# A change to a kernel

A Trainium2 kernel in raw Bass. Each change is traced through the code before it is run; then its result is given, and at the end why.

## The inputs

From the reference program:

~~~python
kernel_name = 'mk_adaln_ffn_d1_seqx_r4_737d5c'
~~~

The reference program's inputs, by name, type and shape:

~~~text
x: float32 [8, 256, 512]
cond_2048: float32 [8, 512]
L0_cond_W_emb: float32 [512, 1024]
L0_cond_b_emb: float32 [1024]
L0_cond_g_norm: float32 [512]
L0_cond_W_qkv: float32 [512, 1536]
L0_cond_g_q: float32 [32]
L0_cond_g_k: float32 [32]
L0_cond_W_out: float32 [512, 512]
L0_ffn_down_w: float32 [512, 256]
L0_ffn_down_b: float32 [256]
L0_ffn_up_w: float32 [256, 512]
L0_ffn_up_b: float32 [512]
L0_ffn_router_w: float32 [512, 8]
L0_ffn_router_b: float32 [8]
L0_ffn_shared_w1: float32 [256, 256]
L0_ffn_shared_b1: float32 [256]
L0_ffn_shared_w2: float32 [256, 256]
L0_ffn_shared_b2: float32 [256]
L0_ffn_core_w: float32 [512, 512]
L0_ffn_core_b: float32 [512]
L0_ffn_e0_w1: float32 [256, 256]
L0_ffn_e0_b1: float32 [256]
L0_ffn_e0_w2: float32 [256, 256]
L0_ffn_e0_b2: float32 [256]
L0_ffn_e1_w1: float32 [256, 512]
L0_ffn_e1_b1: float32 [512]
L0_ffn_e1_w2: float32 [512, 256]
L0_ffn_e1_b2: float32 [256]
L0_ffn_e2_w1: float32 [256, 768]
L0_ffn_e2_b1: float32 [768]
L0_ffn_e2_w2: float32 [768, 256]
L0_ffn_e2_b2: float32 [256]
L0_ffn_e3_w1: float32 [256, 1024]
L0_ffn_e3_b1: float32 [1024]
L0_ffn_e3_w2: float32 [1024, 256]
L0_ffn_e3_b2: float32 [256]
L0_ffn_e4_w1: float32 [256, 256]
L0_ffn_e4_b1: float32 [256]
L0_ffn_e4_w2: float32 [256, 256]
L0_ffn_e4_b2: float32 [256]
L0_ffn_e5_w1: float32 [256, 512]
L0_ffn_e5_b1: float32 [512]
L0_ffn_e5_w2: float32 [512, 256]
L0_ffn_e5_b2: float32 [256]
L0_ffn_e6_w1: float32 [256, 768]
L0_ffn_e6_b1: float32 [768]
L0_ffn_e6_w2: float32 [768, 256]
L0_ffn_e6_b2: float32 [256]
L0_ffn_e7_w1: float32 [256, 1024]
L0_ffn_e7_b1: float32 [1024]
L0_ffn_e7_w2: float32 [1024, 256]
L0_ffn_e7_b2: float32 [256]
~~~

## The kernel

This version passes the check below. Parts that the changes do not touch are left out, as marked.

~~~python
from contextlib import ExitStack
import concourse.bass as bass
from concourse import mybir
ALU = mybir.AluOpType
ACT = mybir.ActivationFunctionType
AX = mybir.AxisListType
F32 = mybir.dt.float32
F32R = mybir.dt.float32r
BF16 = mybir.dt.bfloat16
I32 = mybir.dt.int32
U32 = mybir.dt.uint32
P = 128
HID = [256, 512, 768, 1024, 256, 512, 768, 1024]
HEADS = 16
EPS = 1e-6
COST_LAMBDA = 1e-7
SHARED_SCALE = 0.1
class Sem:
    def __init__(self, sem):
        self.sem, self.count = sem, 0
    def inc(self, ins, by=1):
        ins.then_inc(self.sem, by)
        self.count += by
        return self.count
def adaln_moe_program(nc, a, out):
    x, cond = a["x"], a["cond"]
    NB, SEQ, D = x.shape
    L = a["up_w"].shape[0]
    E = len(HID)
    NT = NB * SEQ // P
    TB = SEQ // P
    KC = D // P
    LC = L // P
    DH = D // HEADS
    HG = 4
    LAG = 6
    NG = HEADS // HG
    BLK = 256
    HB = BLK // P
    NBK = [h // BLK for h in HID]
    B0 = [sum(NBK[:e]) for e in range(E + 1)]
    NEB = B0[E]
    MAXB = max(NBK)
    ST = 2 * P
    REGION = NB * SEQ + ST + 1
    FRONT = NB // 2
    MAXT = 2 * NB * SEQ // ST + E
    RING = 12
    UNIT = 512
    VW = DH + 1
    PVW = 96
    QW = 3 * DH
# ... lines 53 to 55 left out
    slots_dram = nc.dram_tensor("slots_scratch", [E * REGION, L], F32).ap()
    y_dram = nc.dram_tensor("y_scratch", [(MAXT + 1) * ST, L], F32).ap()
    ght_dram = nc.dram_tensor("ght_scratch", [P, NB, 2, LC * SEQ], F32).ap()
    NHALF = 2 * (NEB + 2)
    split_dram = nc.dram_tensor("split_scratch", [P, NHALF, 2, UNIT], F32).ap()
    with ExitStack() as top:
        def sbt(name, shape, dt=F32, ctx=top):
            return ctx.enter_context(nc.sbuf_tensor(name, shape, dt))
        def sem(name):
            return top.enter_context(nc.semaphore(name))
        bank = {n: top.enter_context(nc.psum_tensor("ps_" + n, [P, 512], F32))
# ... lines 67 to 79 left out
        KX = 2 * E + 1
        b1_col = sbt("b1_col", [P, NEB * HB])
        sb1_col = sbt("sb1_col", [P, HB])
        before = sbt("before", [P, P], BF16)
# ... lines 84 to 88 left out
        EARLY = 6
        SHARED_SLOT = EARLY - 1
        early = sbt("early", [P, EARLY * 4 * LC * BLK], F32R)
        ring_early = early[:].rearrange("p (r w s n) -> p r w s n", r=EARLY, w=2, s=2)
        d_misc, d_ws, d_early, d_we = sem("d_misc"), sem("d_ws"), sem("d_early"), [sem(f"d_we{e}") for e in range(E)]
        MISC = 2
        QB = 2
        xt_or_ght = sbt("xt_or_ght", [P, 2 * KC * SEQ], F32R)
        d_gh = [sem("d_gh0"), sem("d_gh1")]
        def load_gh(eng, buf, q):
            for s in range(2):
                eng.dma_start(buf[:, s, :].rearrange("p (b n) -> p b n", b=QB).bitcast(F32),
                              ght_dram[:, q * QB:(q + 1) * QB, s, :]).then_inc(d_gh[q % 2], 16)
        ght_early = xt_or_ght[:].rearrange("p (s n) -> p s n", s=2)
        def load_slot(eng, ring_slot, k, done):
            eng.dma_start(ring_slot.rearrange("p w s n -> p (w s n)").bitcast(F32),
                          split_dram[:, 2 * k + 2:2 * k + 4, :, :].rearrange("p w s n -> p (w s n)")).then_inc(done, 16)
        def expert_of(k):
            return next(e for e in range(E) if B0[e] <= k < B0[e + 1])
        v_step = Sem(sem("v_step"))
        v_chosen, e_rank, v_slot, d_slots = sem("v_chosen"), sem("e_rank"), sem("v_slot"), sem("d_slots")
        def ranks(pe, b, to):
            pe.wait_ge(v_chosen, b + 1)
            for t in range(TB):
                o = to[:, t * E:(t + 1) * E]
                pe.matmul(o, before[:], chosen[:, t, :], start=True, stop=False)
                mm = pe.matmul(o, ones[:], chosen_sum[:, t, :], start=False, stop=True)
            mm.then_inc(e_rank, 1)
        def place(dve, b, ranks_at):
            def step(ins):
                dve.wait_ge(v_step.sem, v_step.inc(ins))
# ... lines 120 to 128 left out
        def scatter(pool, b):
            pool.wait_ge(v_slot, b + 1)
            for t in range(TB):
                for k in range(2):
                    i = b * TB + t
                    pool.indirect_dma_start(
                        out=slots_dram, out_offset=bass.IndirectOffsetOnAxis(ap=slot_idx[:, k, i:i + 1], axis=0),
                        in_=gh_tok[:, t, :], in_offset=None, bounds_check=E * REGION - 1,
                        oob_is_err=True).then_inc(d_slots, 16)
        with ExitStack() as ph:
            def sb(name, shape, dt=F32):
                return sbt(name, shape, dt, ph)
            def pair(name, shape):
                return sb(name + "_hi", shape, F32R), sb(name + "_lo", shape, F32R)
            w_qkv = [early[:, i * KC * 3 * D:(i + 1) * KC * 3 * D].rearrange("p (c n) -> p c n", c=KC) for i in range(2)]
            assert 2 * KC * 3 * D == EARLY * 4 * LC * BLK
            w_out = pair("w_out", [P, KC, D])
            w_core = pair("w_core", [P, KC, D])
            LE = L + E
# ... lines 148 to 195 left out
            def stack_free(eng, b, h):
                eng.wait_ge(v_Tlo, NG * b + h // HG + 1)
                if h >= 8:
                    eng.wait_ge(e_ST, HEADS * b + h - 8 + 1)
                elif b >= 1:
                    eng.wait_ge(e_ST, HEADS * b)
                    if h >= HG:
                        eng.wait_ge(e_down, TB * b)
            def by_feature(g, part):
                pieces = group_T[:, g % 2, :].rearrange("p (i n) -> p i n", i=4)
                return pieces[:, 0:4:3, :] if part else pieces[:, 1:3, :]
            def stack_of(h):
                return stacks[0:QW, h % 8, :]
# ... lines 209 to 239 left out
            HALF_STEPS = [(10, 13)] + [(1, 3, 5, 8, 10, 13, 15)] * (NB - 2) + [()]
            ZERO_STEPS = (0, 3, 6, 9, 12)
            ZEROS = len(ZERO_STEPS) + 1
# ... lines 243 to 247 left out
            def x_split(b):
                return 2 * (KC + b)
            def half_buf(u):
                return passage[:, 2 * (u % 2):2 * (u % 2) + 2, :]
            def wait_halves(eng, b):
                n = sum(len(steps) for steps in HALF_STEPS[:b + 1])
                if HALF_STEPS[b]:
                    eng.wait_ge(d_split[0], 16 * ((n + 1) // 2))
                    eng.wait_ge(d_split[1], 16 * (n // 2))
# ... lines 257 to 264 left out
            NPART = len(parts)
            T_STEPS = tuple(HG * (g - 1) for g in range(2, NG))
            down_bank = b_a[0], b_pv
            def chunk_bank(b, n):
                return (b_mm, b_pv, b_t[0], b_a[0], b_s[0], b_s[1])[n] if b == 0 else b_mm
            def stage_of(n):
                return stage[n]
            W_QKV_PARTS, W_OUT_PARTS, W_CORE_PARTS, W_DOWN_PARTS = KC, KC + 1, KC + 2, KC + 3
            block = ph.enter_context(nc.Block())
            SMALL = 2
            ROWS = 4
            P_IDENT, P_ZEROS, P_CONSTS, P_VONES, P_EYE = 2, 3, 7, 9, 9 + KC
            E_CONDT, E_ADA, E_ADAT = 1, 1 + KC, 2 + KC
            V_CONDT, V_AFFINE, V_GAINS = 1, 2, 3
            @block.sync
            def _(sp):
                def load_emb(c):
                    sp.dma_start(emb_stage[c], a["w_emb"].rearrange("(c p) n -> p c n", p=P)[:, c, :]).then_inc(d_wemb[c], 16)
                def load_small():
                    sp.dma_start(bemb_col[:], a["b_emb"]).then_inc(d_small, 16)
                    sp.dma_start(gnorm_col[:], a["g_norm"]).then_inc(d_small, 16)
                def load_rows():
                    sp.dma_start(gqk[:], a["g_q"].partition_broadcast(P)).then_inc(d_rows, 16)
                    sp.dma_start(gk_b[:], a["g_k"].partition_broadcast(P)).then_inc(d_rows, 16)
                    sp.dma_start(down_bias[:], a["down_b"].partition_broadcast(P)).then_inc(d_rows, 16)
                    sp.dma_start(router_bias[:], a["router_b"].partition_broadcast(P)).then_inc(d_rows, 16)
                def load_part(n):
                    src, _, size = parts[n]
                    if n >= KC:
                        sp.wait_ge(v_wsplit.sem, (1, 3, 4)[n - KC])
                    dst = stage_of(n)[:, 0:size]
                    if len(src.shape) == 3:
                        dst = dst.rearrange("p (c n) -> p c n", c=KC)
                    sp.dma_start(dst, src).then_inc(d_w[n % KC], 16)
                def load_x(b):
                    sp.dma_start(resid[:, b * TB:(b + 1) * TB, :], xt_dram[:, b * TB:(b + 1) * TB, :]).then_inc(d_x[b % 4], 16)
# ... lines 301 to 316 left out
                def load_half(u):
                    if u >= 2:
                        sp.wait_ge(p_half, u - 1)
                    sp.dma_start(half_src[:, u % 2, :], halves[u]).then_inc(d_half[u % 2], 16)
                def store_half(u):
                    sp.wait_ge(p_half, u + 1)
                    sp.dma_start(split_dram[:, u, :, :], half_buf(u).bitcast(F32)).then_inc(d_split[u % 2], 16)
                def build_stack(b, h):
                    stack_free(sp, b, h)
                    g, j = h // HG, h % HG
                    pieces = group_T[j * DH:(j + 1) * DH, g % 2, :].rearrange("p (i n) -> p i n", i=4).bitcast(F32)
                    for r in range(2):
                        sp.dma_start(stacks[r * DH:(r + 1) * DH, h % 8, :].rearrange("p (a n) -> p a n", a=2).bitcast(F32),
                                     pieces[:, r:r + 3:2, :]).then_inc(d_stack[h % 8], 16)
                def store_ght(b):
                    sp.wait_ge(v_ghT, b + 1)
                    sp.dma_start(ght_dram[:, b, :, :], half_split[:].bitcast(F32)).then_inc(d_ght, 16)
# ... lines 334 to 340 left out
                def fill_zeros(i):
                    n = (MAXT + 1) * ST // P // len(ZERO_STEPS)
                    assert n * P * len(ZERO_STEPS) == (MAXT + 1) * ST
                    sp.dma_start(y_dram.rearrange("(n p) d -> p n d", p=P)[:, i * n:(i + 1) * n, :],
                                 gh_tok[:, 0, :].unsqueeze(1).to_broadcast([P, n, L])).then_inc(d_yzero, 16)
                def fill_zero_rows():
                    sp.dma_start(slots_dram.rearrange("(e r) d -> e r d", r=REGION)[:, 0, :], gh_tok[0:E, 0, :]).then_inc(d_yzero, 16)
                for h in range(2 * HG):
                    build_stack(0, h)
                for b in range(NB):
                    for s in range(HEADS + LAG):
# ... lines 352 to 367 left out
                        if b == NB - 1 and s == HEADS - 2:
# ... lines 369 to 372 left out
                            load_slot(sp, ring_early[:, SHARED_SLOT], -1, d_ws)
                            for k in range(EARLY - 1):
                                load_slot(sp, ring_early[:, k], k, d_early)
                    if b + 1 < NB:
# ... lines 377 to 399 left out
                def bias(i):
                    pool.tensor_tensor(resid[:, i, :], resid[:, i, :], bias_out[:, 0, :], ALU.add).then_inc(p_bias, 1)
                def between(b, n):
                    if n == 0 and b == 0:
                        pool.wait_ge(d_bias, 32)
                        pool.tensor_tensor(bias_out[:, 0, :], bias_out[:, 0, :], bias_out[:, 1, :], ALU.add).then_inc(p_bias, 1)
                        pool.wait_ge(p_bias, 1)
                    if n < TB:
                        pool.wait_ge(v_xs, TB * (b + 1))
                        pool.wait_ge(a_ssx, TB * (b + 1))
                        bias(b * TB + n)
# ... lines 411 to 427 left out
                def half_lo(u):
                    pool.wait_ge(a_half, u + 1)
                    pool.tensor_tensor(half_buf(u)[:, 1, :], half_src[:, u % 2, :], half_buf(u)[:, 0, :].bitcast(F32),
                                       ALU.subtract).then_inc(p_half, 1)
# ... lines 432 to 445 left out
                def row_squares(b):
                    act.wait_ge(d_x[b % 4], 16 * (b // 4 + 1))
                    for t in range(TB):
                        i = b * TB + t
                        if i >= 2:
                            act.wait_ge(a_ssx, i - 1)
                        act.activation(junk[:, i % 2, :], resid[:, i, :], ACT.Square,
                                       accum_out=ssx[:, i:i + 1]).then_inc(a_ssx, 1)
                def split_hi(n):
                    act.wait_ge(d_w[n % KC], 16 * (n // KC + 1))
                    if n == W_QKV_PARTS:
                        act.wait_ge(p_const, P_EYE)
                    _, (hi, _), size = parts[n]
                    a_wsplit.inc(act.activation(hi, stage_of(n)[:, 0:size], ACT.Copy))
                def x_affine(b):
                    for c in range(KC):
                        src = (b_t[1], b_a[1])[c // 2][:, (c % 2) * SEQ:(c % 2 + 1) * SEQ]
                        if c % 2 == 0:
                            act.wait_ge(e_xT, 2 * b + c // 2 + 1)
                        if c == 0:
                            act.wait_ge(e_xT, 2 * b + 2)
                        act.activation(xs[:, c * SEQ:(c + 1) * SEQ], src, ACT.Identity,
                                       bias=aff_shift[:, c, b:b + 1], scale=aff_scale[:, c, b:b + 1]).then_inc(a_xaff, 1)
                def select_heads(b):
                    if b >= 1:
                        act.wait_ge(e_core, TB * b)
                    r0 = 1 if b >= 1 else 0
                    act.activation(stacks[QW:QW + HG, r0 * HG:2 * HG, SEQ:2 * SEQ].rearrange("p (r j) n -> p r j n", j=HG),
                                   ident[QW:QW + HG, QW:QW + HG].unsqueeze(1).unsqueeze(3).to_broadcast([HG, 2 - r0, HG, SEQ]),
                                   ACT.Copy).then_inc(a_sel, 1)
                def copy_chunk(b, n):
                    act.wait_ge(e_qkv, 6 * b + n + 1)
                    src = chunk_bank(b, n)
                    if n < 4:
                        act.activation(qkraw[:, b % 2, n, :], src[:], ACT.Copy).then_inc(a_mm, 1)
                    else:
                        act.activation(v_tok[:, n - 4, :, 0:DH], src[:].rearrange("p (h d) -> p h d", d=DH),
                                       ACT.Copy).then_inc(a_mm, 1)
                def squares(n):
                    if n >= 2:
                        act.wait_ge(v_ss, n - 1)
                    act.wait_ge(e_qkv, n + 1)
                    act.activation(sq[:, n % 2, :], chunk_bank(0, n)[:], ACT.Square).then_inc(a_sq, 1)
                def T_hi(b, g):
                    act.wait_ge(e_T, NG * b + g + 1)
                    if b >= 1 or g >= 2:
                        act.wait_ge(e_S, HEADS * b + HG * (g - 1))
                    act.activation(by_feature(g, 0), b_t[0][:].rearrange("p (a n) -> p a n", a=2), ACT.Copy).then_inc(a_Thi, 1)
                def build_high(b, h):
                    stack_free(act, b, h)
                    j = h % HG
                    act.dma_start(stacks[2 * DH:QW, h % 8, :].bitcast(F32),
                                  group_T[j * DH:(j + 1) * DH, h // HG % 2, SEQ:3 * SEQ].bitcast(F32)).then_inc(d_stack[h % 8], 16)
                def load_table(func):
                    if a_table.count:
                        act.wait_ge(a_table.sem, a_table.count)
                    a_table.inc(act.activation(table_in[:], ident[0:1, 0:1], func))
                def exp(b, h):
                    act.wait_ge(e_ST, HEADS * b + h + 1)
                    act.activation(att[:, h % 4, :], b_a[h % 2][:], ACT.Exp).then_inc(a_exp, 1)
                def half_hi(u):
                    act.wait_ge(d_half[u % 2], 16 * (u // 2 + 1))
                    if u >= 2:
                        act.wait_ge(d_split[u % 2], 16 * (u // 2))
                    act.activation(half_buf(u)[:, 0, :], half_src[:, u % 2, :], ACT.Copy).then_inc(a_half, 1)
# ... lines 511 to 603 left out
            def _(dve):
                def step(ins):
                    dve.wait_ge(v_step.sem, v_step.inc(ins))
                def rsqrt(dst, tmp, src, mean_over):
                    step(dve.tensor_scalar(src, src, 1.0 / mean_over, EPS, ALU.mult, ALU.add))
                    step(dve.tensor_single_scalar(tmp.bitcast(I32), src.bitcast(I32), 1, ALU.logical_shift_right))
                    step(dve.tensor_scalar(dst.bitcast(I32), tmp.bitcast(I32), -1, 0x5F3759DF, ALU.mult, ALU.add))
                    for _ in range(3):
                        newton(dst, tmp, src)
                def newton(dst, tmp, src):
                    step(dve.tensor_tensor(tmp, dst, dst, ALU.mult))
                    step(dve.scalar_tensor_tensor(out=tmp, in0=tmp, scalar=-0.5, in1=src, op0=ALU.mult, op1=ALU.mult))
                    step(dve.scalar_tensor_tensor(out=dst, in0=tmp, scalar=1.5, in1=dst, op0=ALU.add, op1=ALU.mult))
                def rsqrt_part(part, dst, tmp, src, mean_over):
                    if part > 0:
                        newton(dst, tmp, src)
                    else:
                        step(dve.tensor_scalar(src, src, 1.0 / mean_over, EPS, ALU.mult, ALU.add))
                        step(dve.tensor_single_scalar(tmp.bitcast(I32), src.bitcast(I32), 1, ALU.logical_shift_right))
                        step(dve.tensor_scalar(dst.bitcast(I32), tmp.bitcast(I32), -1, 0x5F3759DF, ALU.mult, ALU.add))
                def split_lo(n):
                    dve.wait_ge(a_wsplit.sem, n + 1)
                    _, (hi, lo), size = parts[n]
                    v_wsplit.inc(dve.tensor_tensor(lo, stage_of(n)[:, 0:size], hi.bitcast(F32), ALU.subtract))
                def split_lo_piece(n, i, pieces):
                    dve.wait_ge(a_wsplit.sem, n + 1)
                    _, (hi, lo), size = parts[n]
                    at = slice(i * size // pieces, (i + 1) * size // pieces)
                    ins = dve.tensor_tensor(lo[:, at], stage_of(n)[:, at], hi[:, at].bitcast(F32), ALU.subtract)
                    if i == pieces - 1:
                        v_wsplit.inc(ins)
                def scale_x(b):
                    for t in range(TB):
                        i = b * TB + t
                        dve.tensor_scalar(xs[:, t * D:(t + 1) * D], resid[:, i, :], rx[:, i:i + 1], None,
                                          ALU.mult).then_inc(v_xs, 1)
                def split_x_chunk(c):
                    dve.wait_ge(a_xaff, c + 1)
                    hi, lo = (w[:, c, :] for w in xt)
                    dve.tensor_copy(hi, xs[:, c * SEQ:(c + 1) * SEQ]).then_inc(v_xT, 1)
                    dve.wait_ge(v_xT, 2 * c + 1)
                    dve.tensor_tensor(lo, xs[:, c * SEQ:(c + 1) * SEQ], hi.bitcast(F32), ALU.subtract).then_inc(v_xT, 1)
                def split_x(b):
                    dve.wait_ge(a_xaff, KC * (b + 1))
                    hi, lo = (w.rearrange("p c s -> p (c s)") for w in xt)
                    dve.tensor_copy(hi, xs[:]).then_inc(v_xT, 1)
                    dve.wait_ge(v_xT, x_split(b) - 1)
                    dve.tensor_tensor(lo, xs[:], hi.bitcast(F32), ALU.subtract).then_inc(v_xT, 1)
                def sum_squares(b, n):
                    if b == 0:
                        dve.wait_ge(a_sq, n + 1)
                    else:
                        dve.wait_ge(p_sq, 4 * (b - 1) + n + 1)
                    dve.tensor_reduce(ss[:, n, :], sq[:, n % 2, :].rearrange("p (h d) -> p h d", d=DH),
                                      AX.X, ALU.add).then_inc(v_ss, 1)
                def head_norms(b):
                    dve.wait_ge(v_ss, 4 * (b + 1))
                    if b == 0:
                        dve.wait_ge(a_mm, 4)
                    flat = lambda t: t[:].rearrange("p n h -> p (n h)")
                    rsqrt(flat(rs), rs_b[:], flat(ss), DH)
                    dve.wait_ge(p_gq, 2 * (b + 1))
                def normalise(b, ns, heads=slice(0, HEADS)):
                    for n in ns:
                        q = qkraw[:, b % 2, n, :].rearrange("p (h d) -> p h d", d=DH)[:, heads, :]
                        dve.tensor_tensor(q, q, rs[:, n, heads].unsqueeze(2).to_broadcast([P, heads.stop - heads.start, DH]),
                                          ALU.mult).then_inc(v_qn, 1)
                def T_lo(b, g):
                    dve.wait_ge(a_Thi, NG * b + g + 1)
                    dve.tensor_tensor(by_feature(g, 1), b_t[0][:].rearrange("p (a n) -> p a n", a=2),
                                      by_feature(g, 0).bitcast(F32), ALU.subtract).then_inc(v_Tlo, 1)
                def choose(b):
                    tiles = slice(b * TB, (b + 1) * TB)
                    dve.wait_ge(v_logits, TB * (b + 1))
                    for t in range(TB):
                        ins = dve.max(top8[:, t, :], logits[:, b * TB + t, :])
                        v_step.inc(ins)
                    dve.wait_ge(v_step.sem, v_step.count)
# ... lines 682 to 697 left out
                def norm(b, g):
                    dve.wait_ge(e_PV, NG * b + g + 1)
                    pv = b_pv[:].rearrange("p (t n) -> p t n", t=TB)[:, :, 0:HG * VW].rearrange("p t (j w) -> p t j w", w=VW)
                    dve.reciprocal(rden[:], pv[:, :, :, DH]).then_inc(v_rden, 1)
                    dve.wait_ge(v_rden, NG * b + g + 1)
                    for t in range(TB):
                        o = o_tok[:, t, g * HG * DH:(g + 1) * HG * DH].rearrange("p (j d) -> p j d", d=DH)
                        dve.tensor_tensor(o, pv[:, t, :, 0:DH], rden[:, t, :].unsqueeze(2).to_broadcast([P, HG, DH]),
                                          ALU.mult).then_inc(v_norm, 1)
                def row_max(b, h):
                    dve.wait_ge(e_S, HEADS * b + h + 1)
                    dve.tensor_reduce(rowmax[:, (h // HG) % 2, :, h % HG], b_s[h % 2][:].rearrange("p (t k) -> p t k", t=TB),
                                      AX.X, ALU.max).then_inc(v_max, 1)
                dve.wait_ge(e_ada, E_CONDT)
                dve.tensor_copy(condT[:], b_s[0][:, 0:KC * NB].rearrange("p (c b) -> p c b", b=NB)).then_inc(v_ada, 1)
# ... lines 713 to 827 left out
            def _(pe):
                def three(out_ap, lhs, rhs, first, last):
                    pe.matmul(out_ap, lhs[0], rhs[0], start=first, stop=False)
                    pe.matmul(out_ap, lhs[0], rhs[1], start=False, stop=False)
                    return pe.matmul(out_ap, lhs[1], rhs[0], start=False, stop=last)
# ... lines 833 to 844 left out
                CHUNKS = [(0, 0), (0, 1), (1, 0), (1, 1), (0, 2), (1, 2)]
# ... lines 846 to 886 left out
                def max_T(b, g):
                    pe.wait_ge(v_max, HEADS * b + HG * (g + 1))
                    if g == 0:
                        pe.wait_ge(a_xaff, KC * min(b + 2, NB))
                    else:
                        pe.wait_ge(v_mrow, 2 * (NG * b + g))
                    for t in range(TB):
                        mm = pe.transpose(b_t[1][0:HG, t * P:(t + 1) * P], rowmax[:, g % 2, t, :], ident[:])
                    mm.then_inc(e_mT, 1)
                def scores_T(b, h):
# ... lines 897 to 903 left out
                    else:
                        if b >= 1:
                            pe.wait_ge(v_ghT, b)
                        pe.wait_ge(a_xaff, KC * min(b + 2, NB))
                    st = stacks[0:QW + HG, h % 8, :]
                    for k in range(TB):
# ... lines 910 to 942 left out
                def feat(w, c):
                    return w[:, c // 2, (c % 2) * SEQ:(c % 2 + 1) * SEQ]
                def y_T(b):
                    pe.wait_ge(v_oT, 2 * (b + 1))
                    if b == 0:
                        pe.wait_ge(v_wsplit.sem, W_OUT_PARTS)
                    for f in range(KC):
                        for c in range(KC):
                            mm = three(b_s[f // 2][:, (f % 2) * SEQ:(f % 2 + 1) * SEQ],
                                       [w[:, c, f * P:(f + 1) * P] for w in w_out], [feat(w, c) for w in oT],
                                       c == 0, c == KC - 1)
                        if f % 2 == 1:
                            mm.then_inc(e_yT, 1)
# ... lines 956 to 968 left out
                def core(b, t):
                    if t == 0:
                        pe.wait_ge(a_gyhi, 2 * (b + 1))
                        pe.wait_ge(v_gylo, 2 * (b + 1))
                    for c in range(KC):
                        mm = three(b_s[t][:], [feat(w, c)[:, t * P:(t + 1) * P] for w in gyT],
                                   [w[:, c, :] for w in w_core], c == 0, c == KC - 1)
                    mm.then_inc(e_core, 1)
                def gh_T(b):
                    pe.wait_ge(a_gh, TB * (b + 1))
                    pe.wait_ge(v_logits, TB * (b + 1))
                    for c in range(LC):
                        for t in range(TB):
                            mm = pe.transpose(b_a[0][:, c * SEQ + t * P:c * SEQ + (t + 1) * P], gh_tok[:, t, c * P:(c + 1) * P], ident[:])
                    mm.then_inc(e_ghT, 1)
# ... lines 984 to 998 left out
                pe.wait_ge(v_adarow, 1)
                for f in range(2 * KC):
                    mm = pe.transpose(b_s[1][:, f * NB:(f + 1) * NB], ada_row[:, f * P:(f + 1) * P], ident[0:NB, 0:NB])
                mm.then_inc(e_ada, 1)
                for c in range(KC):
                    for n in range(4):
                        qkv(0, n, c)
                x_T(1)
                for n in range(4, 6):
                    for c in range(KC):
                        qkv(0, n, c)
                qk_T(0, 0)
                for b in range(NB):
                    for s in range(HEADS + LAG + 1):
                        if s < HEADS and b + 1 < NB:
                            qkv(b + 1, s // HG, s % HG)
                        if b == 0 and s == 0:
                            qk_T(0, 1)
                        if s in T_STEPS:
                            qk_T(b, s // HG + 1)
                        if s == HEADS + 1:
                            max_T(b, NG - 1)
                        if LAG <= s < HEADS + LAG:
                            scores_T(b, s - LAG)
                        if 1 <= s <= HEADS:
                            scores(b, s - 1)
                        if s > LAG:
                            values(b, s - LAG - 1)
                        if HG < s < HEADS and s % HG == 1:
                            max_T(b, s // HG - 1)
                    o_T(b)
                    if b >= 1:
                        ranks(pe, b - 1, b_pv)
                    if b + 1 < NB:
                        for c in range(1, KC):
                            qkv(b + 1, 4, c)
                    y_T(b)
                    if b + 1 < NB:
                        for c in range(KC):
                            qkv(b + 1, 5, c)
                        qk_T(b + 1, 0)
                    if b + 2 < NB:
                        x_T(b + 2)
                    down(b)
                    if b + 1 < NB:
                        qk_T(b + 1, 1)
                    core(b, 0)
                    gh_T(b)
                    core(b, 1)
        with ExitStack() as ph:
            def sb(name, shape, dt=F32):
                return sbt(name, shape, dt, ph)
            def pair(name, shape):
                return sb(name + "_hi", shape, F32R), sb(name + "_lo", shape, F32R)
            acc = sb("acc", [P, NT, L])
            ring_late = sb("ring_late", [P, RING - EARLY, 2, 2, LC * BLK], F32R)
            def ring_slot(r):
                return ring_early[:, r] if r < EARLY else ring_late[:, r - EARLY]
            ght_late = sb("ght_late", [P, 2, QB * LC * SEQ], F32R)
            ght_buf = ght_early, ght_late[:]
            hid_f = sb("hid_f", [P, 2, HB, ST])
            hid = pair("hid", [P, 2, HB, ST])
            x_slots = gh_tok
            assert ST == TB * P
            xT = pair("x_T", [P, LC * ST])
            y_slots = sb("y_slots", [P, 2, L])
            w_up_t = sb("w_up", [P, LC, 2, D], F32R)
            w_up = w_up_t[:, :, 0, :], w_up_t[:, :, 1, :]
            count_i = sb("count_i", [P, E], I32)
            tiles_f = sb("tiles_f", [P, E])
            first_f = sb("first_f", [P, E + 1])
            row_f = sb("row_f", [P, 3, E])
            route_i = sb("route_i", [P, 3, E + 1], I32)
            y_rows = sb("y_rows", [P, 2, NT])
            y_idx = sb("y_idx", [P, 2, NT], U32)
            picked = sb("picked2", [P, 2, NT, E])
            ex = sb("ex", [P, NT, E])
            gate = sb("gate", [P, 2, NT])
            gate_by_row = sb("gate_by_row", [P, 2, NT])
            is_lower = sb("is_lower", [P, 4, NT])
            zz = sb("zz", [P, 4, NT])
            gx = sb("gx", [P, NT, KX])
            corr_rhs = sb("corr_rhs", [KX, L])
            table_of, told = sb("table_of", [1, 1]), sb("told", [1, E])
            accT = pair("accT", [P, 2, LC * P])
            YR, YL = 8, 4
            LOWER_SLOT, UPPER_SLOT, SHARED_AGAIN = 8, 10, 11
            assert NEB + LOWER_SLOT >= 2 * RING + B0[E - 1] - NEB and B0[E - 1] % RING < LOWER_SLOT and NEB % RING <= LOWER_SLOT
            y_lower = ring_late[:, LOWER_SLOT - EARLY:LOWER_SLOT - EARLY + 2].bitcast(F32).rearrange("p r w s (i l) -> p (r w s i) l", l=L)
            y_upper = ring_late[:, UPPER_SLOT - EARLY].bitcast(F32).rearrange("p w s (i l) -> p (w s i) l", l=L)
            gxT = sb("gxT", [KX, NT * P])
            assert LC * BLK == D == UNIT
            d_out = sem("d_out")
            d_pad, d_xs, d_y, d_m = sem("d_pad"), sem("d_xs"), sem("d_y"), sem("d_m")
            d_lower, d_ws_again, s_lower, s_stored = [sem(f"d_lower{g}") for g in range(NT // YL)], sem("d_ws_again"), sem("s_lower"), sem("s_stored")
            d_gh_again, p_by_row = sem("d_gh_again"), Sem(sem("p_by_row"))
            d_got = [sem(f"d_got{r}") for r in range(YR)]
            pk, vk = Sem(sem("pk")), Sem(sem("vk"))
            v_tiles, v_rows, v_idx = sem("v_tiles"), sem("v_rows"), sem("v_idx")
            v_gate, a_gate, v_gates = sem("v_gate"), sem("a_gate"), sem("v_gates")
            e_h, a_gelu, v_hhi, v_hlo = sem("e_h"), sem("a_gelu"), sem("v_hhi"), sem("v_hlo")
            e_y, a_y, a_table = sem("e_y"), sem("a_y"), sem("a_table2")
            e_x, a_xhi, v_xlo = sem("e_x"), sem("a_xhi"), sem("v_xlo")
            d_up, d_corr, a_expert = sem("d_up"), sem("d_corr"), sem("a_expert")
            e_count, v_count = sem("e_count"), sem("v_count")
            e_gxT, v_gxT, e_corr, v_sum = sem("e_gxT"), sem("v_gxT"), sem("e_corr"), sem("v_sum")
            e_aT, a_ahi, v_alo, e_up, v_up = sem("e_aT"), sem("a_ahi"), sem("v_alo"), sem("e_up"), sem("v_up")
            h_bank = ((bank["mm"], bank["pv"]), (bank["t0"], bank["t1"]))
            y_bank = ((bank["s0"], bank["s1"]), (bank["a0"], bank["a1"]))
            x_bank = bank["a1"]
            rank_bank, count_bank = y_bank[1]
            H0, Y0, PER_TILE = FRONT * HB, FRONT * 2, MAXB * HB
            def event(T, k, hb):
                return T * PER_TILE + (H0 + k * HB + hb + 1)
            def step_of(nb, k, hb):
                return 1 + (MAXB - nb) * HB if (k, hb) == (nb - 1, HB - 1) else 1
            def first_tiles(eng, first, upto):
                if not first:
                    eng.wait_ge(v_tiles, 1)
                    first.append(0)
                while len(first) <= upto:
                    e = len(first)
                    first.append(eng.value_load(route_i[0:1, 0, e:e + 1], min_val=e, max_val=MAXT - E + e))
            def rows(dram, first):
                return dram[bass.ds(first, ST), :].rearrange("(t p) d -> p t d", p=P)
            P_ZERO, P_CONST, P_BY_ROW = 1, 3, 6
            def load_blocks(eng, k0, k1):
                for k in range(k0, k1):
                    load_slot(eng, ring_slot(k % RING), k, d_we[expert_of(k)])
            def gather(pool, to, k, i, done):
                pool.indirect_dma_start(
                    out=to, out_offset=None, in_=y_dram,
                    in_offset=bass.IndirectOffsetOnAxis(ap=y_idx[:, k, i:i + 1], axis=0),
                    bounds_check=(MAXT + 1) * ST - 1, oob_is_err=True).then_inc(done, 16)
            block = ph.enter_context(nc.Block())
            @block.sync
            def _(sp):
                load_gh(sp, ght_buf[1], 1)
                sp.wait_ge(v_rows, 1)
                sp.wait_ge(pk.sem, P_ZERO)
                for e in range(E):
                    r = sp.value_load(route_i[0:1, 1, e:e + 1], min_val=e * REGION + 1, max_val=(e + 1) * REGION - ST)
                    sp.dma_start(rows(slots_dram, r), y_slots[:]).then_inc(d_pad, 16)
                first = []
                first_tiles(sp, first, 1)
                sp.wait_ge(d_slots, 16 * 2 * NT)
                sp.wait_ge(d_pad, 16 * E)
                for e in range(E):
                    first_tiles(sp, first, e + 1)
                    if e == E - 3:
                        sp.dma_start(corr_rhs[E:2 * E, :], a["e_b2"]).then_inc(d_corr, 16)
                        sp.dma_start(corr_rhs[2 * E:KX, :], a["s_b2"].unsqueeze(0)).then_inc(d_corr, 16)
                    with sp.Fori(first[e], first[e + 1]) as T:
                        sp.wait_ge(e_x, T + 1)
                        sp.dma_start(x_slots[:], rows(slots_dram, nc.s_assert_within(
                            (T - first[e]) * ST + e * REGION, e * REGION, (e + 1) * REGION - ST,
                            skip_runtime_bounds_check_because="T is a tile of expert e, which has at most REGION // ST"))).then_inc(d_xs, 16)
                sp.wait_ge(e_x, first[E] + 1)
                sp.dma_start(x_slots[:], rows(slots_dram, 0)).then_inc(d_xs, 16)
                sp.wait_ge(d_y, first[E - 1] * 16 + 32)
                for e in range(E):
                    sp.dma_start(corr_rhs[e:e + 1, :], y_dram[bass.ds(first[e] * ST + ST, 1), :]).then_inc(d_m, 16)
                sp.wait_ge(d_y, first[E] * 16 + 16)
                sp.sem_inc(s_stored, 1)
                for i in range(NT):
                    sp.wait_ge(v_up, i + 1)
                    sp.dma_start(out_dram[:, i, :], resid[:, i, :]).then_inc(d_out, 16)
                sp.wait_ge(d_out, 16 * NT)
            @block.gpsimd
            def _(pool):
                pk.inc(pool.memset(y_slots[:], 0.0))
                pk.inc(pool.memset(gx[:, :, E:2 * E], 1.0))
                pk.inc(pool.memset(gx[:, :, 2 * E:KX], SHARED_SCALE))
                scatter(pool, NB - 1)
                def gates_by_row():
                    def step(ins):
                        pool.wait_ge(p_by_row.sem, p_by_row.inc(ins))
                    pool.wait_ge(v_gates, 1)
                    pool.wait_ge(v_idx, 1)
                    for k in range(2):
                        step(pool.tensor_tensor(is_lower[:, 2, :], gate[:, 0, :], is_lower[:, k, :], ALU.mult))
                        step(pool.tensor_tensor(is_lower[:, 3, :], gate[:, 1, :], is_lower[:, 1 - k, :], ALU.mult))
                        step(pool.tensor_tensor(gate_by_row[:, k, :], is_lower[:, 2, :], is_lower[:, 3, :], ALU.add))
                    assert p_by_row.count == P_BY_ROW
                def load_in_turn(k0, k1):
                    for k in range(k0, k1):
                        load_blocks(pool, k, k + 1)
                        n = k + 1 - max(B0[expert_of(k)], EARLY - 1)
                        pool.wait_ge(d_we[expert_of(k)], 16 * n)
                pool.wait_ge(e_y, Y0)
                gates_by_row()
                pool.wait_ge(a_expert, 1)
                load_in_turn(EARLY - 1, RING)
                for e in range(1, E):
                    k0, k1 = RING + B0[e - 1], min(RING + B0[e], NEB)
                    if k0 < k1:
                        pool.wait_ge(a_expert, e)
                        load_in_turn(k0, k1)
                pool.dma_start(w_up_t[:].bitcast(F32), split_dram[:, NHALF - LC:NHALF, :, :]).then_inc(d_up, 16)
                for q in range(2, NB // QB):
                    for s in range(2):
                        pool.dma_start(ght_buf[q % 2][:, s, :].rearrange("p (b n) -> p b n", b=QB).bitcast(F32),
                                       ght_dram[:, q * QB:(q + 1) * QB, s, :]).then_inc(d_gh_again, 16)
                    pool.wait_ge(d_gh_again, 32 * (q - 1))
                pool.wait_ge(a_expert, expert_of(SHARED_AGAIN) + 1)
                load_slot(pool, ring_slot(SHARED_AGAIN), -1, d_ws_again)
                pool.wait_ge(v_idx, 1)
                pool.wait_ge(s_lower, 1)
                for i in range(NT):
                    gather(pool, y_lower[:, i, :], 0, i, d_lower[i // YL])
                pool.wait_ge(s_stored, 1)
                for i in range(NT):
                    if i >= YR:
                        pool.wait_ge(v_sum, i - YR + 1)
                    gather(pool, y_upper[:, i % YR, :], 1, i, d_got[i % YR])
            @block.scalar
            def _(act):
                def gelu(bank_, k, hb, bias):
                    return act.activation(hid_f[:, k % 2, hb, :], bank_[:, 0:ST], ACT.Gelu, bias=bias)
                act.wait_ge(v_gate, 1)
                act.activation(ex[:], ex[:], ACT.Exp).then_inc(a_gate, 1)
                act.wait_ge(v_gate, 2)
                act.activation(zz[:, 2, :], zz[:, 2, :], ACT.Exp).then_inc(a_gate, 1)
                act.activation(table_of[:], ident[0:1, 0:1], ACT.Gelu).then_inc(a_table, 1)
                act.wait_ge(d_misc, 16 * MISC)
                first = []
                for u in range(FRONT + 1):
                    if u < FRONT:
                        for hb in range(HB):
                            act.wait_ge(e_h, u * HB + hb + 1)
                            gelu(h_bank[u % 2][hb], u, hb, sb1_col[:, hb:hb + 1]).then_inc(a_gelu, 1)
                    if u >= 1:
                        for tt in range(2):
                            act.wait_ge(e_y, (u - 1) * 2 + tt + 1)
                            act.activation(acc[:, (u - 1) * 2 + tt, :], y_bank[(u - 1) % 2][tt][:, 0:L], ACT.Copy,
                                           scale=SHARED_SCALE).then_inc(a_y, 1)
                act.wait_ge(pk.sem, P_ZERO)
                act.dma_start(rows(y_dram, 0), y_slots[:]).then_inc(d_y, 16)
                first_tiles(act, first, 1)
                act.wait_ge(e_x, 2)
                act.activation(xT[0][:], x_bank[:], ACT.Copy).then_inc(a_xhi, 1)
                for e in range(E):
                    nb = NBK[e]
                    first_tiles(act, first, e + 1)
                    with act.Fori(first[e], first[e + 1]) as T:
                        for k in range(nb):
                            for hb in range(HB):
                                act.wait_ge(e_h, event(T, k, hb))
                                g = (B0[e] + k) * HB + hb
                                gelu(h_bank[k % 2][hb], k, hb, b1_col[:, g:g + 1]).then_inc(a_gelu, step_of(nb, k, hb))
                        act.wait_ge(e_x, T + 3)
                        act.activation(xT[0][:], x_bank[:], ACT.Copy).then_inc(a_xhi, 1)
                        act.wait_ge(d_y, T * 16 + 16)
                        if e == E - 1:
                            act.sem_inc(s_lower, 1)
                        for tt in range(2):
                            act.wait_ge(e_y, T * 2 + (Y0 + tt + 1))
                            act.activation(y_slots[:, tt, :], y_bank[0][tt][:, 0:L], ACT.Copy).then_inc(a_y, 1)
                        act.wait_ge(a_y, T * 2 + (Y0 + 2))
                        act.dma_start(rows(y_dram, T * ST + ST), y_slots[:]).then_inc(d_y, 16)
                    act.activation(told[:, e:e + 1], ident[0:1, 0:1], ACT.Copy).then_inc(a_expert, 1)
                for j in range(NB - FRONT + 1):
                    if j < NB - FRONT:
                        for hb in range(HB):
                            act.wait_ge(e_h, event(first[E], j, hb))
                            gelu(h_bank[j % 2][hb], j, hb, sb1_col[:, hb:hb + 1]).then_inc(a_gelu, 1)
                    if j >= 1:
                        for tt in range(2):
                            act.wait_ge(e_y, first[E] * 2 + (Y0 + (j - 1) * 2 + tt + 1))
                            act.activation(acc[:, (FRONT + j - 1) * 2 + tt, :], y_bank[j % 2][tt][:, 0:L], ACT.Copy,
                                           scale=SHARED_SCALE).then_inc(a_y, 1)
                for i in range(NT):
                    act.wait_ge(e_aT, i + 1)
                    if i >= 2:
                        act.wait_ge(e_up, i - 1)
                    act.activation(accT[0][:, i % 2, :], bank[("t0", "t1")[i % 2]][:, 0:LC * P], ACT.Copy).then_inc(a_ahi, 1)
            @block.vector
            def _(dve):
                def step(ins):
                    dve.wait_ge(vk.sem, vk.inc(ins))
                def split_hid(k, hb, done, by):
                    dve.wait_ge(a_gelu, done)
                    dve.tensor_copy(hid[0][:, k % 2, hb, :], hid_f[:, k % 2, hb, :]).then_inc(v_hhi, by)
                    dve.wait_ge(v_hhi, done)
                    dve.tensor_tensor(hid[1][:, k % 2, hb, :], hid_f[:, k % 2, hb, :], hid[0][:, k % 2, hb, :].bitcast(F32),
                                      ALU.subtract).then_inc(v_hlo, by)
                def logits_down():
                    step(dve.tensor_reduce(zz[:, 0, :], logits[:], AX.X, ALU.max))
                    dve.tensor_tensor(ex[:], logits[:], zz[:, 0, :].unsqueeze(2).to_broadcast([P, NT, E]),
                                      ALU.subtract).then_inc(v_gate, 1)
                def probabilities():
                    dve.wait_ge(a_gate, 1)
                    step(dve.tensor_reduce(zz[:, 0, :], ex[:], AX.X, ALU.add))
                    step(dve.reciprocal(zz[:, 1, :], zz[:, 0, :]))
                    step(dve.tensor_tensor(picked[:, 1], onehot[:, 1], ex[:], ALU.mult))
                    step(dve.tensor_reduce(zz[:, 2, :], picked[:, 1], AX.X, ALU.add))
                    step(dve.tensor_tensor(zz[:, 2, :], zz[:, 2, :], zz[:, 1, :], ALU.mult))
                    dve.tensor_tensor(zz[:, 2, :], zz[:, 2, :], zz[:, 1, :], ALU.subtract).then_inc(v_gate, 1)
                def gates():
                    dve.wait_ge(a_gate, 2)
                    step(dve.tensor_scalar(zz[:, 3, :], zz[:, 2, :], 1.0, None, ALU.add))
                    step(dve.reciprocal(gate[:, 0, :], zz[:, 3, :]))
                    step(dve.tensor_tensor(gate[:, 1, :], gate[:, 0, :], zz[:, 2, :], ALU.mult))
                    for k in range(2):
                        step(dve.tensor_tensor(picked[:, k], onehot[:, k], gate[:, k, :].unsqueeze(2).to_broadcast([P, NT, E]), ALU.mult))
                    step(dve.tensor_tensor(picked[:, 0], picked[:, 0], picked[:, 1], ALU.add))
                    dve.wait_ge(pk.sem, P_CONST)
                    dve.tensor_scalar(gx[:, :, 0:E], picked[:, 0], -1.0, 1.0, ALU.mult, ALU.add).then_inc(v_gates, 1)
                logits_down()
                place(dve, NB - 1, rank_bank)
                dve.wait_ge(e_count, 1)
                dve.tensor_copy(counts[:], count_bank[:, 0:E]).then_inc(v_count, 1)
                dve.wait_ge(v_count, 1)
                step(dve.tensor_tensor(row_f[:, 0, :], region0[:], counts[:], ALU.add))
                dve.tensor_copy(route_i[:, 1, 0:E], row_f[:, 0, :]).then_inc(v_rows, 1)
                probabilities()
                def tiles():
                    step(dve.tensor_copy(count_i[:], counts[:]))
                    step(dve.tensor_single_scalar(count_i[:], count_i[:], ST.bit_length() - 1, ALU.logical_shift_right))
                    step(dve.tensor_copy(tiles_f[:], count_i[:]))
                    step(dve.tensor_scalar(first_f[:, 0:1], counts[:, 0:1], 0.0, None, ALU.mult))
                    for e in range(E):
                        step(dve.scalar_tensor_tensor(out=first_f[:, e + 1:e + 2], in0=tiles_f[:, e:e + 1], scalar=1.0,
                                                      in1=first_f[:, e:e + 1], op0=ALU.add, op1=ALU.add))
                    dve.tensor_copy(route_i[:, 0, :], first_f[:]).then_inc(v_tiles, 1)
                def route():
                    step(dve.tensor_scalar(row_f[:, 2, :], first_f[:, 0:E], 1.0 + 1.0 / ST, float(ST), ALU.add, ALU.mult))
                    step(dve.tensor_tensor(row_f[:, 2, :], row_f[:, 2, :], region0[:], ALU.subtract))
                    for k in range(2):
                        step(dve.tensor_tensor(picked[:, k], onehot[:, k], row_f[:, 2, :].unsqueeze(1).to_broadcast([P, NT, E]), ALU.mult))
                    step(dve.tensor_reduce(y_rows[:], picked[:], AX.X, ALU.add))
                    step(dve.tensor_tensor(y_rows[:], y_rows[:], slotf[:], ALU.add))
                    by_row = picked[:, 0, 0:2 * NT // E, :].rearrange("p a e -> p (a e)").rearrange("p (k i) -> p k i", k=2)
                    v0, v1 = y_rows[:, 0, :], y_rows[:, 1, :]
                    vk.inc(dve.tensor_tensor(is_lower[:, 0, :], v0, v1, ALU.is_lt))
                    vk.inc(dve.tensor_tensor(is_lower[:, 1, :], v1, v0, ALU.is_lt))
                    vk.inc(dve.tensor_tensor(by_row[:, 0, :], v0, v1, ALU.min))
                    step(dve.tensor_tensor(by_row[:, 1, :], v0, v1, ALU.max))
                    dve.tensor_copy(y_idx[:], by_row).then_inc(v_idx, 1)
                def add_lower(i):
                    dve.wait_ge(d_lower[i // YL], 16 * YL)
                    step(dve.scalar_tensor_tensor(out=acc[:, i, :], in0=y_lower[:, i, :], scalar=gate_by_row[:, 0, i:i + 1],
                                                  in1=acc[:, i, :], op0=ALU.mult, op1=ALU.add))
                tiles()
                first = []
                for u in range(FRONT):
                    for hb in range(HB):
                        split_hid(u, hb, u * HB + hb + 1, 1)
                    if u == 0:
                        gates()
                    if u == 1:
                        route()
                first_tiles(dve, first, 1)
                for q in range(NT // 4):
                    dve.wait_ge(e_gxT, q + 1)
                    dve.tensor_copy(gxT[:, q * 4 * P:(q + 1) * 4 * P], h_bank[q // 2][q % 2][0:KX, :]).then_inc(v_gxT, 1)
                dve.wait_ge(a_xhi, 1)
                dve.tensor_tensor(xT[1][:], x_bank[:], xT[0][:].bitcast(F32), ALU.subtract).then_inc(v_xlo, 1)
                for e in range(E):
                    nb = NBK[e]
                    first_tiles(dve, first, e + 1)
                    with dve.Fori(first[e], first[e + 1]) as T:
                        for k in range(nb):
                            for hb in range(HB):
                                split_hid(k, hb, event(T, k, hb), step_of(nb, k, hb))
                        dve.wait_ge(a_xhi, T + 2)
                        dve.tensor_tensor(xT[1][:], x_bank[:], xT[0][:].bitcast(F32), ALU.subtract).then_inc(v_xlo, 1)
                dve.wait_ge(p_by_row.sem, P_BY_ROW)
                for j in range(NB - FRONT):
                    for hb in range(HB):
                        split_hid(j, hb, event(first[E], j, hb), 1)
                    for i in range(j * 2, (j + 1) * 2):
                        add_lower(i)
                for i in range(NT + 2):
# ... lines 1373 to 1392 left out
            def _(pe):
                def terms(lhs, rhs):
                    return ((lhs[0], rhs[0]), (lhs[0], rhs[1]), (lhs[1], rhs[0]))
                def hidden(out_bank, slot, hb, x_by_feature):
                    k_terms = []
                    for c in range(LC):
                        o = c * BLK + hb * P
                        k_terms += terms([ring_slot(slot)[:, 0, i, o:o + P] for i in range(2)], x_by_feature(c))
                    for i, (l, r) in enumerate(k_terms):
                        mm = pe.matmul(out_bank[:, 0:ST], l, r, start=i == 0, stop=i == len(k_terms) - 1)
                    return mm
                def output(banks, slot, parity, hb, first_of_tile, last_of_tile):
                    for tt in range(2):
                        lhs = [w[:, parity, hb, tt * P:(tt + 1) * P] for w in hid]
                        for i, (l, r) in enumerate(terms(lhs, [ring_slot(slot)[:, 1, s, hb * L:(hb + 1) * L] for s in range(2)])):
                            mm = pe.matmul(banks[tt][:, 0:L], l, r, start=first_of_tile and i == 0, stop=last_of_tile and i == 2)
                        if last_of_tile:
                            mm.then_inc(e_y, 1)
                def shared_hidden(u, slot):
                    q = u // QB
                    if u % QB == 0:
                        if u < FRONT:
                            pe.wait_ge(d_gh[q % 2], 32)
                        else:
                            pe.wait_ge(d_gh_again, 32 * (q - 1))
                    for hb in range(HB):
                        hidden(h_bank[u % 2][hb], slot, hb,
                               lambda c: [ght_buf[q % 2][:, s, (u % QB) * LC * SEQ + c * SEQ:(u % QB) * LC * SEQ + (c + 1) * SEQ]
                                          for s in range(2)]).then_inc(e_h, 1)
                def x_T(ready):
                    pe.wait_ge(d_xs, ready)
                    for c in range(LC):
                        for t in range(2):
                            mm = pe.transpose(x_bank[:, c * ST + t * P:c * ST + (t + 1) * P], x_slots[:, t, c * P:(c + 1) * P], ident[:])
                    mm.then_inc(e_x, 1)
# ... lines 1428 to 1454 left out
                for e in range(E):
                    nb = NBK[e]
                    if e == 0:
                        pe.wait_ge(d_early, 16 * (EARLY - 1))
                    if B0[e + 1] >= EARLY:
                        pe.wait_ge(d_we[e], 16 * (B0[e + 1] - max(B0[e], EARLY - 1)))
                    slots = [(B0[e] + k) % RING for k in range(nb)]
                    def expert_hidden(T, k):
                        for hb in range(HB):
                            hidden(h_bank[k % 2][hb], slots[k], hb,
                                   lambda c: [w[:, c * ST:(c + 1) * ST] for w in xT]).then_inc(e_h, step_of(nb, k, hb))
# ... lines 1466 to 1490 left out
                def corr(i):
                    if i >= 2:
                        pe.wait_ge(v_sum, i - 1)
                    pe.matmul(h_bank[0][i % 2][:, 0:L], gxT[:, i * P:(i + 1) * P], corr_rhs[:], start=True, stop=True).then_inc(e_corr, 1)
# ... lines 1495 to 1522 left out
def kernel(**inputs):
# ... lines 1524 to 1527 left out
    E = len(HID)
# ... lines 1529 to 1545 left out
    aps = {n: nc.dram_tensor(f"in_{n}", v.shape, mybir.dt.from_np(v.dtype), kind="ExternalInput").ap()
           for n, v in arrays.items()}
    out = nc.dram_tensor("out_0", c["x"].shape, F32, kind="ExternalOutput").ap()
# ... lines 1549 to 1552 left out
~~~

## The check

Each version is built for the chip and then run in the instruction-level simulator with its race detector on. The run must end, and the outputs must be finite and agree with the reference within bounds. A version can fail by a data race, a semaphore race, a deadlock, NaN or inf, wrong values, a read of memory that it has not written, or a refusal by the build. The simulator fills memory that was never written with NaN and refuses most reads of bytes that still belong to an earlier tile.

## Change 1, to the kernel above

~~~diff
--- before.py
+++ after.py
@@ -1181,10 +1181,12 @@
                         step(pool.tensor_tensor(gate_by_row[:, k, :], is_lower[:, 2, :], is_lower[:, 3, :], ALU.add))
                     assert p_by_row.count == P_BY_ROW
                 def load_in_turn(k0, k1):
-                    for k in range(k0, k1):
-                        load_blocks(pool, k, k + 1)
-                        n = k + 1 - max(B0[expert_of(k)], EARLY - 1)
-                        pool.wait_ge(d_we[expert_of(k)], 16 * n)
+                    for k in range(k0, k1, 2):
+                        end = min(k + 2, k1)
+                        load_blocks(pool, k, end)
+                        for e in sorted({expert_of(i) for i in range(k, end)}):
+                            n = min(end, B0[e + 1]) - max(B0[e], EARLY - 1)
+                            pool.wait_ge(d_we[e], 16 * n)
                 pool.wait_ge(e_y, Y0)
                 gates_by_row()
                 pool.wait_ge(a_expert, 1)
~~~

### Trace

1. The diff has one hunk, in `load_in_turn` on gpsimd. The loop now steps by 2, with `end = min(k + 2, k1)`. `load_blocks(pool, k, end)` issues up to two DMAs, and one wait per expert touched follows. It touches ring slots `k % RING`, reads of `split_dram`, and the semaphores `d_we[e]`. No tile, bank or shape changes.

2. Constants. `HID` divided by 256 gives `NBK = [1,2,3,4,1,2,3,4]`, so `B0 = [0,1,3,6,10,11,13,16,20]` and `NEB = 20`. `RING` is 12 and `EARLY` is 6. Pool's calls are (5,12), then for e=1 (12,13), e=2 (13,15), e=3 (15,18), e=4 (18,20). For e=5, k0 = 22 exceeds k1 = 20, so nothing loads.

3. Are the new wait counts right, in particular where a pair straddles two experts? Call (5,12) runs as follows:
   - k=5, end=7 holds blocks 5 (expert 2) and 6 (expert 3). e=2 gives min(7,6)-max(3,5) = 1, wait 16. e=3 gives 7-6 = 1, wait 16.
   - k=7, end=9: e=3 gives 9-6 = 3, wait 48.
   - k=9, end=11: e=3 gives 10-6 = 4, wait 64. e=4 gives 11-10 = 1, wait 16.
   - k=11, end=12: e=5 gives 12-11 = 1, wait 16.

   Each value equals 16 times the loads issued so far on that semaphore.

4. The later calls:
   - (12,13): e=5 gives 13-11 = 2, wait 32.
   - (13,15): e=6 gives 15-13 = 2, wait 32.
   - (15,18), first pair 15 and 16: e=6 gives 16-13 = 3, wait 48; e=7 gives 17-16 = 1, wait 16. Then k=17 alone: e=7 gives 2, wait 32.
   - (18,20): e=7 gives 20-16 = 4, wait 64.

   None exceeds what was issued, so Pool cannot wait for a load that comes later in its own stream.

5. Can a wait be met by the wrong mix of increments, now that two DMAs share a semaphore? The Trainium skill's page on DMA warns that with two DMAs in flight on one semaphore, a wait for the earlier DMA's count can pass on the later one's early engine increments. Take blocks 7 and 8 on `d_we[3]`: the value stands at 16 before issue, and the only Pool wait is for 48, which needs all 32 new increments. No Pool wait for 32 on `d_we[3]` remains. Block 9 is issued only after 48, so it cannot fill in either. For `d_we[7]`, block 17 is issued only after 16 has been reached by block 16 alone.

6. Does PE hold an intermediate wait? Its printed line is `pe.wait_ge(d_we[e], 16 * (B0[e + 1] - max(B0[e], EARLY - 1)))`. That is 16, 64, 16, 32, 48 and 64 for e = 2 to 7, and the totals issued are 1, 4, 1, 2, 3 and 4 loads. Each is the final value, reached only when every block of the expert has landed. Lines 1428 to 1454 and 1466 to 1490 are left out of the PE code; no use of `d_we` in them can be read.

7. Can the second load of a pair reach a slot sooner than its guard allows? Pairs never cross a call. Call (5,12) follows `a_expert >= 1` and writes slots 5 to 11; slot 5 is the shared slot and 6 to 11 are in `ring_late`. Block 12 writes slot 0 (block 0, expert 0), behind `a_expert >= 1`. Blocks 13 and 14 write slots 1 and 2, which are expert 1's, behind `a_expert >= 2`. Blocks 15 to 17 write slots 3 to 5, expert 2's, behind 3. Blocks 18 and 19 write slots 6 and 7 behind 4; expert 3 owns 6 to 9. The removed per-block waits guarded no slot, since each covered only the load just issued.

8. Do the two loads overlap each other? Slots k%12 and (k+1)%12 differ, and the source halves 2k+2..2k+3 and 2k+4..2k+5 are disjoint reads.

9. Do later users of the ring still follow the loads? Every group ends in full waits, so `load_slot(..., SHARED_AGAIN)` into slot 11 comes after block 11 has landed, and it also waits for `a_expert >= 6`. The gathers into slots 8 and 9 and into 10 likewise follow the waits on blocks 8 to 10.

10. Python and descriptor load: `e` and `end` are local to `load_in_turn`, so the outer `for e in range(1, E)` is untouched. Each load moves 2*2*512*4 = 8192 contiguous bytes per partition. The skill's hang page names too many descriptors for the Pool carveout as a cause. The same queue carries several gathers in flight (four per `d_lower`), and two row-contiguous copies are few and simple beside that.

11. Weighing. No fault was met. The riskiest new access is the paired write of blocks 7 and 8 under `d_we[3]`; `pool.wait_ge(d_we[e], 16 * n)` with n=3, together with PE's wait for 64, closes it. The forecast is a pass, with slight doubt from the unseen PE lines.

Verdict before the run: it passes the check (chance of passing: 93 in 100).

### Result

The version passed the check. It also gave the right result on a Trainium2 chip.

## Why change 1 passed

A near version failed with a semaphore race:

~~~text
SemaphoreRace: Pool (I-8339) waits for semaphore $106 d_we3 >= 16, which can be met by Pool (I-8335) (incremented it to 16) and also by Pool (I-8337) (incremented it to 32): on hardware the wait may pass after either.
~~~

From that version to this one:

~~~diff
--- before.py
+++ after.py
@@ -1182,9 +1182,10 @@
                     assert p_by_row.count == P_BY_ROW
                 def load_in_turn(k0, k1):
-                    for k in range(k0, k1):
-                        load_blocks(pool, k, k + 1)
-                        if k > k0:
-                            n = k - max(B0[expert_of(k - 1)], EARLY - 1)
-                            pool.wait_ge(d_we[expert_of(k - 1)], 16 * n)
+                    for k in range(k0, k1, 2):
+                        end = min(k + 2, k1)
+                        load_blocks(pool, k, end)
+                        for e in sorted({expert_of(i) for i in range(k, end)}):
+                            n = min(end, B0[e + 1]) - max(B0[e], EARLY - 1)
+                            pool.wait_ge(d_we[e], 16 * n)
                 pool.wait_ge(e_y, Y0)
                 gates_by_row()
~~~

The place most likely to break is a semaphore shared by two loads in flight. `load_blocks(pool, k, end)` puts blocks 7 and 8 together on `d_we[3]`. The line that keeps this right is `n = min(end, B0[e + 1]) - max(B0[e], EARLY - 1)`: each wait asks for every load issued so far on that expert's semaphore. Block 6 is waited for at 16 before block 7 is issued. The next Pool wait is 48, after both 7 and 8, and then 64 after block 9. PE waits only for 64, the final count.

The near version issued load k and then waited for block k-1, with `n = k - max(B0[expert_of(k - 1)], EARLY - 1)`. At k=7 that is 7 - 6 = 1, a wait for 16 after block 7 had been issued. This matches the message: `d_we3 >= 16` can be met by I-8335 (to 16, likely block 6) or I-8337 (to 32, likely block 7).

The rule is in the message and in the Trainium skill's DMA page: engine completions of a later DMA can fill an earlier one's count. The version here never waits for an intermediate count with a later load outstanding, and its chip run was right.

The trace in hindsight. The forecast was right. Step 5 decided it: from 16, the wait for 48 needs both new loads, and no Pool wait for 32 remains on `d_we[3]`. Steps 3 and 4 supply the counts, which recount correctly for all the pairs, and step 6's PE values of 16, 64, 16, 32, 48 and 64 equal the totals issued. Step 6 left open the PE lines that are not printed; the passing run shows no race from them in the simulator. Step 10 judged the Pool descriptor load without a total; the correct chip run settles that for this version.

To carry over. When DMA loads on one semaphore are batched or pipelined, check that every increment a wait does not count is ordered after that wait or after the increments it counts. A wait for an earlier count with a later load already issued is a race when that load's increment is ordered after neither.
